# A change to a kernel

A Trainium2 kernel in raw Bass. Each change is traced through the code before it is run; then its result is given, and at the end why.

## The inputs

From the reference program:

~~~python
kernel_name = 'mk_seq_preln_d1_jaxref_r8_926a77'
_drawn_inputs = setup_inputs
def setup_inputs(seed: int=0):
    np.random.seed(seed)
    _w = jnp.asarray
    def _L0_attn_setup():
        import jax, jax.numpy as jnp
        import numpy as np
        HIDDEN = 256
        HEADS = 32
        HEAD_DIM = HIDDEN // HEADS
        MAX_POS = 64
        TABLE = 2 * MAX_POS - 1
        def _rel_bias(rel_pos, seq_len):
            pos = jnp.arange(seq_len)
            rel = pos[None, :] - pos[:, None] + (MAX_POS - 1)
            rel = jnp.clip(rel, 0, TABLE - 1)
            return rel_pos[rel].mean(axis=-1)
        key = jax.random.key(seed)
        k = jax.random.split(key, 6)
        B, S = (16, 64)
        return {'hidden_states': jax.random.normal(k[0], (B, S, HIDDEN), dtype=jnp.float32), 'wq': jax.random.normal(k[1], (HIDDEN, HIDDEN), dtype=jnp.float32) * 0.02, 'wk': jax.random.normal(k[2], (HIDDEN, HIDDEN), dtype=jnp.float32) * 0.02, 'wv': jax.random.normal(k[3], (HIDDEN, HIDDEN), dtype=jnp.float32) * 0.02, 'wo': jax.random.normal(k[4], (HIDDEN, HIDDEN), dtype=jnp.float32) * 0.02, 'rel_pos': jax.random.normal(k[5], (TABLE, HEAD_DIM), dtype=jnp.float32)}
    _L0_attn_in = _L0_attn_setup()
    def _L0_ffn_setup():
        import jax, jax.numpy as jnp
        import numpy as np
        GROUP_SIZE = 64
        def ternary_quant(w_fp32, g=GROUP_SIZE):
            w = w_fp32.astype(jnp.bfloat16)
            w_g = w.reshape(-1, g)
            scale = jnp.clip(jnp.mean(jnp.abs(w_g), axis=-1, keepdims=True), 1e-08, None)
            q = jnp.clip(jnp.round(w_g / scale), -1, 1)
            w_hat = (q * scale).reshape(w.shape)
            return w + jax.lax.stop_gradient(w_hat - w)
        def rms_norm(x):
            eps = jnp.finfo(x.dtype).eps.astype(jnp.float32)
            xf = x.astype(jnp.float32)
            inv = jax.lax.rsqrt(jnp.mean(xf * xf, axis=-1, keepdims=True) + eps)
            return (xf * inv).astype(x.dtype)
        key = jax.random.key(seed)
        k1, k2, k3 = jax.random.split(key, 3)
        B, S, D = (2, 256, 256)
        H = 4 * D
        x = jax.random.normal(k1, (B, S, D), dtype=jnp.float32).astype(jnp.bfloat16)
        w_gate_up = jax.random.normal(k2, (2 * H, D), dtype=jnp.float32) * 0.02
        w_proj = jax.random.normal(k3, (D, H), dtype=jnp.float32) * 0.02
        return {'x': x, 'w_gate_up': w_gate_up, 'w_proj': w_proj}
    _L0_ffn_in = _L0_ffn_setup()
    _d = {'L0_attn_hidden_states': _L0_attn_in['hidden_states'], 'L0_attn_wq': _L0_attn_in['wq'], 'L0_attn_wk': _L0_attn_in['wk'], 'L0_attn_wv': _L0_attn_in['wv'], 'L0_attn_wo': _L0_attn_in['wo'], 'L0_attn_rel_pos': _L0_attn_in['rel_pos'], 'L0_ffn_w_gate_up': _L0_ffn_in['w_gate_up'], 'L0_ffn_w_proj': _L0_ffn_in['w_proj']}
    _x0 = _d['L0_attn_hidden_states']
    _d['L0_attn_hidden_states'] = jax.random.normal(jax.random.fold_in(jax.random.key(seed), 1), (8, 512, 256), dtype=_x0.dtype)
    del _x0
    return _d
def setup_inputs(seed=0):
    import zlib
    import numpy as np
    out = dict(_drawn_inputs(seed))
    spreads = {}
    factors = {'L0_attn_wq': 8.0,
     'L0_attn_wk': 8.0,
     'L0_attn_wv': 8.0,
     'L0_attn_wo': 8.0,
     'L0_attn_rel_pos': 8.0}
    for name, (base, spread) in spreads.items():
        noise = np.random.default_rng([zlib.crc32(name.encode()), seed]).standard_normal(out[name].shape)
        drawn = base * np.exp(spread * noise) if base else spread * noise
        out[name] = jnp.asarray(drawn.astype(out[name].dtype))
    for name, factor in factors.items():
        out[name] = (out[name] * factor).astype(out[name].dtype)
    return out
~~~

## The kernel

This version passes the check below. Parts that the changes do not touch are left out, as marked.

~~~python
import concourse.bass as bass
from concourse import mybir
from contextlib import ExitStack
F32 = mybir.dt.float32
BF16 = mybir.dt.bfloat16
F16 = mybir.dt.float16
ALU = mybir.AluOpType
ACT = mybir.ActivationFunctionType
AX = mybir.AxisListType
P = 128
B, S, D = 8, 512, 256
H, HD = 32, 8
T = S // P
C = D // P
GH = 4
GB = H // GH
NG = B * GB
BY_DVE = GH - 1
NBUF = 4
MAX_POS = 64
TABLE = 2 * MAX_POS - 1
KB = S // 32
NEAR = 160
EXT = 1024
PARTS = 3
QK_ROWS = 6 * HD
FAR_ROWS = PARTS * KB
S_ROWS = QK_ROWS + FAR_ROWS
ALL_ROWS = S_ROWS + PARTS
VW = 2 * HD
FF = 4 * D
FT = 2 * FF // P
QG = 64
LN_EPS = 1e-5
RMS_EPS = 1.1920928955078125e-07
UP = 256.0
NT = B * T
FIRST_BANKS = (0, 1, 4, 5)
R0 = S - MAX_POS
N_GU = FT // 4
def span(eng, count, step, body):
    for u in range(step):
        body(0, u)
    with eng.Fori(1, count // step - 1) as q:
        for u in range(step):
            body(q, u)
    for u in range(step):
        body(count // step - 1, u)
def least(q, step, u, n):
    return q * step + u >= n if isinstance(q, int) else True
def below(q, step, u, n, count):
    return q * step + u + n < count if isinstance(q, int) else True
def make_link(eng, s_own):
    count = [0]
    marks = {}
    def mark(ins, what):
        count[0] += 1
        ins.then_inc(s_own, 1)
        marks[what] = count[0]
    def landed(what):
        eng.wait_ge(s_own, marks[what])
    def link(ins):
        mark(ins, "")
        landed("")
    def reset():
        eng.sem_clear(s_own)
        count[0] = 0
    return link, reset, mark, landed
def build(nc, x, wq_t, wk_t, wv_t, wo_t, rel, rel_rev, w_gu, w_p, eye, anti, hot_c, far_hi, far_lo, key_rows, out):
    with ExitStack() as ctx:
        def sb(name, shape, dt=F32):
            return ctx.enter_context(nc.sbuf_tensor(name, shape, dt))
        def scratch(name, shape, dt):
            return nc.dram_tensor(name, shape, dt).ap()
# ... lines 75 to 91 left out
        d["ps"] = ctx.enter_context(nc.psum_tensor("ps", [P, 8, S], F32))
        with ExitStack() as inner:
            d["v_all"] = inner.enter_context(nc.sbuf_tensor("v_all", [P, NG, T, GH * HD], F32))
            d["q_op"] = inner.enter_context(nc.sbuf_tensor("q_op", [P, NBUF, GH, S], BF16))
            d["k_op"] = inner.enter_context(nc.sbuf_tensor("k_op", [P, NBUF, GH, S], BF16))
            d["ops_in"] = [inner.enter_context(nc.semaphore(f"ops_in{u}")) for u in range(NBUF)]
            d["parts_out"] = [inner.enter_context(nc.semaphore(f"parts_out{a}")) for a in range(4)]
            d["rows_in"] = inner.enter_context(nc.semaphore("rows_in"))
# ... lines 100 to 103 left out
            with nc.Block() as block:
                @block.sync
                def _(sp):
                    sync(sp)
                @block.gpsimd
                def _(pool):
                    gpsimd(pool)
                @block.vector
                def _(dve):
                    vector(dve)
                @block.scalar
                def _(act):
                    scalar(act)
                @block.tensor
                def _(pe):
                    tensor(pe)
    return nc
def window(kt):
    return max(0, P * kt - 64), min(S, P * kt + P + 64)
def strip(kb):
    lo, hi = max(0, kb - 2) * 32, min(KB, kb + 3) * 32
    return lo, hi, lo - 32 * (kb - 2)
def load_operands(sp, d, g, u):
    row = 0
    for i, n in enumerate((3, 2, 1)):
        sp.dma_start(d["q_op"][row:row + HD * n, u].rearrange("r h s -> r (h s)"),
                     d["q_parts"][g, 0:n].rearrange("a (r h) s -> (a r) (h s)", h=GH)
                     ).then_inc(d["ops_in"][u], 16)
        sp.dma_start(d["k_op"][row:row + HD * n, u].rearrange("r h s -> r (h s)"),
                     d["k_parts"][g, i].rearrange("(r h) s -> r (h s)", h=GH).unsqueeze(0)
                     .broadcast_to([n, HD, GH * S])).then_inc(d["ops_in"][u], 16)
        row += HD * n
def build_projections(nc, d, x, wq_t, wk_t, wv_t, wo_t, rel, rel_rev, w_gu, w_p, eye, anti, hot_c,
                      far_hi, far_lo, key_rows):
    ps, v_all = d["ps"], d["v_all"]
    WB = 3 * D
    NQ = WB // QG
    with ExitStack() as ctx:
        def sb(name, shape, dt=F32):
            return ctx.enter_context(nc.sbuf_tensor(name, shape, dt))
        def sem(name):
            return ctx.enter_context(nc.semaphore(name))
# ... lines 146 to 155 left out
        ext_scr = nc.dram_tensor("ext_scr", [1, EXT], F32).ap()
        ext_parts_scr = nc.dram_tensor("ext_parts_scr", [PARTS, EXT], BF16).ap()
        ends_scr = nc.dram_tensor("ends_scr", [2, PARTS], F32).ap()
# ... lines 159 to 171 left out
        far_rows = sb("far_rows", [FAR_ROWS, S], BF16)
# ... lines 173 to 199 left out
        parts_ready = sem("parts_ready")
        parts_out, rows_in = d["parts_out"], d["rows_in"]
        v_done = sem("v_done")
        v_copied = sem("v_copied")
# ... lines 204 to 210 left out
        far_ready = sem("far_ready")
# ... lines 212 to 216 left out
        HALF = (EXT - P) // 4
# ... lines 218 to 226 left out
        with nc.Block() as block:
            @block.sync
            def _(sp):
                def load(q, u):
                    b = 2 * q + u
                    if least(q, 2, u, 2):
                        sp.wait_ge(xn_ready, b - 1)
                    sp.dma_start(x_sb[:, u, :, :], x[b].rearrange("(t p) d -> p t d", p=P)).then_inc(x_done[u], 16)
                def load_raw(q, u):
                    b = 2 * q + u
                    if least(q, 2, u, 2):
                        sp.wait_ge(raw_parts, 3 * (b - 1))
                    sp.dma_start(w_raw[:, u, 0:2 * D].rearrange("p (n d) -> p n d", n=2),
                                 w_gu[bass.ds(2 * P * b, 2 * P), :].rearrange("(n p) d -> p n d", p=P)
                                 ).then_inc(raw_in[u], 16)
                    sp.dma_start(w_raw[:, u, 2 * D:WB], w_p[P * u:P * u + P, bass.ds(D * q, D)]
                                 ).then_inc(raw_in[u], 16)
# ... lines 244 to 251 left out
                for dst, src in ((anti32, anti), (hot32, hot_c), (far_h, far_hi), (far_l, far_lo),
                                 (keys32, key_rows)):
                    sp.dma_start(dst[:], src).then_inc(rel_in, 16)
                load_raw(0, 1)
                def shifted_rows():
                    sp.wait_ge(ext_ready, 1)
                    sp.dma_start(ext_scr, ext[:]).then_inc(ext_out, 16)
                    sp.dma_start(ext_parts_scr.unsqueeze(0), ext_parts[:]).then_inc(ext_out, 16)
                    sp.dma_start(ends_scr.unsqueeze(0), ends[:]).then_inc(ext_out, 16)
                    sp.wait_ge(ext_out, 48)
                    sp.dma_start(toep[:], bass.AP(ext_scr.tensor, 0, [[1, P], [1, EXT - P]])).then_inc(toep_in, 16)
                    for a in range(PARTS):
                        sp.dma_start(d["near_t"][32 * a:32 * a + 32, :],
                                     bass.AP(ext_parts_scr.tensor, a * EXT + R0 - 32, [[1, 32], [1, NEAR]])
                                     ).then_inc(toep_in, 16)
                        for e in range(2):
                            sp.dma_start(end_cols[KB * a:KB * a + KB, e:e + 1],
                                         ends_scr[e:e + 1, a:a + 1].broadcast_to([KB, 1])).then_inc(toep_in, 16)
                def static_rows():
                    sp.wait_ge(far_ready, 1)
                    n = NBUF * GH
                    for op, lo, rows in ((d["q_op"], QK_ROWS, far_rows), (d["k_op"], QK_ROWS, keys)):
                        hi = lo + rows.shape[0]
                        sp.dma_start(op[lo:hi].rearrange("r u h s -> r (u h) s"),
                                     rows[:].unsqueeze(1).broadcast_to([hi - lo, n, S])).then_inc(rows_in, 16)
                def body(q, u):
                    b = 2 * q + u
                    if below(q, 2, u, 2, B):
                        load(q + 1, u)
                    if isinstance(q, int) and b >= B - 2:
                        for a in range(4):
                            sp.wait_ge(parts_out[a], 16 * PARTS)
                        load_operands(sp, d, b - (B - 2), b - (B - 2))
                    for a in range(4):
                        scr = (d["q_parts"], d["k_parts"])[a // 2]
                        g = GB * b + 4 * (a % 2)
                        sp.wait_ge(parts_ready, 4 * b + a + 1)
                        for i in range(PARTS):
                            sp.dma_start(scr[bass.ds(g, 4), i].rearrange("g r s -> g (r s)"),
                                         split[:, a, i, :]).then_inc(parts_out[a], 16)
                    if below(q, 2, u, 2, B):
                        load_raw(q + 1, u)
                    if isinstance(q, int) and b == 0:
                        shifted_rows()
                    if isinstance(q, int) and b == 1:
                        static_rows()
                span(sp, B, 2, body)
            @block.gpsimd
            def _(pool):
                link, reset, _, _ = make_link(pool, pool_own)
                nc.gpsimd.memset(consts[:, 0, :], -0.5)
                link(nc.gpsimd.memset(consts[:, 1, :], LN_EPS))
                nc.gpsimd.memset(d["bias_q"][:], 0.0).then_inc(bias_zero, 1)
                def roots(q, u):
                    pool.wait_ge(var_ready, 2 * q + u + 1)
                    link(nc.gpsimd.tensor_tensor(var_eps[:], mean_var[:, :, 1], consts[:, 1, :], ALU.add))
                    nc.gpsimd.tensor_tensor(rstd[:], var_eps[:], consts[:, 0, :], ALU.pow).then_inc(rstd_ready, 1)
                def ternary(q, u):
                    b = 2 * q + u
                    pool.wait_ge(sign_ready, b + 1)
                    if least(q, 2, u, 1):
                        pool.wait_ge(hat_ready, b)
                    link(nc.gpsimd.tensor_tensor(w_hat[:].rearrange("p (g e) -> p g e", e=QG),
                                                 w_keep[:].rearrange("p (g e) -> p g e", e=QG),
                                                 w_scale[:].unsqueeze(2).broadcast_to([P, NQ, QG]), ALU.mult))
                    link(nc.gpsimd.tensor_tensor(w_dif[:], w_hat[:], w_bf[:, u], ALU.subtract))
                    nc.gpsimd.tensor_tensor(d["w_hat_gu"][:, bass.ds(2 * b, 2), :],
                                            w_bf[:, u, 0:2 * D].rearrange("p (n d) -> p n d", n=2),
                                            w_dif[:, 0:2 * D].rearrange("p (n d) -> p n d", n=2), ALU.add)
                    nc.gpsimd.tensor_tensor(d["w_hat_p"][:, u, bass.ds(D * q, D)], w_bf[:, u, 2 * D:WB],
                                            w_dif[:, 2 * D:WB], ALU.add).then_inc(hat_ready, 1)
                roots(0, 0)
                def body(q, u):
                    reset()
                    if below(q, 2, u, 1, B):
                        roots(q + u, 1 - u)
                    ternary(q, u)
                span(pool, B, 2, body)
            @block.vector
            def _(dve):
                link, reset, mark, landed = make_link(dve, own)
                def moments(q, u):
                    b = 2 * q + u
                    if least(q, 2, u, 1):
                        dve.wait_ge(xn_ready, b)
                    dve.wait_ge(x_done[u], 16 * q + 16)
                    for t in range(T):
                        last = nc.vector.bn_stats(stats[:, t, :], x_sb[:, u, t, :])
                    link(last)
# ... lines 341 to 362 left out
                def far_bias():
                    dve.wait_ge(id_in, 16)
                    nc.vector.tensor_copy(d["id_16"][:], d["id32"][:])
                    nc.vector.tensor_copy(d["hot"][:], hot32[:])
                    nc.vector.tensor_copy(keys[:], keys32[:])
                    nc.vector.tensor_copy(d["id_bf"][:], d["id32"][:])
                    dve.wait_ge(toep_in, n_toep)
                    link(nc.vector.tensor_scalar(far_h[:], far_h[:], end_cols[:, 0:1], None, ALU.mult))
                    nc.vector.scalar_tensor_tensor(out=far_rows[:], in0=far_l[:], scalar=end_cols[:, 1:2],
                                                   in1=far_h[:], op0=ALU.mult, op1=ALU.add).then_inc(far_ready, 1)
                def g3(a):
                    return a.rearrange("p (g e) -> p g e", e=QG)
                def col(a):
                    return a.unsqueeze(2).broadcast_to([P, NQ, QG])
                def split_qk(q, u, a, step):
                    v, gain = a % 2, (HD ** -0.5, 1.0)[a // 2]
                    if step == 0:
                        dve.wait_ge(head_part, 4 * (2 * q + u) + a + 1)
                        mark(nc.vector.scalar_tensor_tensor(out=rest[:, v, :], in0=ps[:, 2 + a, :], scalar=gain,
                                                            in1=split[:, a, 0, :], op0=ALU.mult,
                                                            op1=ALU.subtract), "rest")
                    elif step == 1:
                        landed("rest")
                        mark(nc.vector.tensor_copy(split[:, a, 1, :], rest[:, v, :]), "second part")
                    else:
                        landed("second part")
                        nc.vector.tensor_tensor(split[:, a, 2, :], rest[:, v, :], split[:, a, 1, :],
                                                ALU.subtract).then_inc(parts_ready, 1)
# ... lines 391 to 405 left out
                    elif step == 3:
                        landed("edge")
                        mark(nc.vector.tensor_tensor(g3(w_big[:]), g3(w_abs[:]), col(w_edge[:]), ALU.is_gt), "big")
                    else:
                        landed("big")
                        nc.vector.tensor_tensor(w_keep[:], w_big[:], w_sgn[:], ALU.mult).then_inc(sign_ready, 1)
                moments(0, 0)
                norm(0, 0)
                bias_means()
                def body(q, u):
                    if not (isinstance(q, int) and q == 0 and u == 0):
                        reset()
                    more = below(q, 2, u, 1, B)
                    if more:
                        moments(q + u, 1 - u)
                    if least(q, 2, u, 1):
                        dve.wait_ge(parts_ready, 4 * (2 * q + u))
                    if more:
                        step_of_signs = lambda step: signs(q, u, step)
                    else:
                        step_of_signs = lambda step: None
                        for step in range(5):
                            signs(q, u, step)
                    split_qk(q, u, 0, 0)
                    step_of_signs(0)
                    split_qk(q, u, 0, 1)
                    step_of_signs(1)
                    split_qk(q, u, 0, 2)
                    if more:
                        norm(q + u, 1 - u)
                    split_qk(q, u, 1, 0)
                    step_of_signs(2)
                    split_qk(q, u, 1, 1)
                    step_of_signs(3)
                    split_qk(q, u, 1, 2)
                    dve.wait_ge(parts_ready, 4 * (2 * q + u) + 1)
                    split_qk(q, u, 2, 0)
                    step_of_signs(4)
                    split_qk(q, u, 2, 1)
                    dve.wait_ge(parts_ready, 4 * (2 * q + u) + 2)
                    split_qk(q, u, 3, 0)
                    split_qk(q, u, 2, 2)
                    split_qk(q, u, 3, 1)
                    split_qk(q, u, 3, 2)
                    if isinstance(q, int) and 2 * q + u == 1:
                        far_bias()
                span(dve, B, 2, body)
                dve.wait_ge(v_copied, T * B)
                nc.vector.memset(ps[:, 6, :], 0.0)
            @block.scalar
            def _(act):
                def copy_T(q, u):
                    b = 2 * q + u
                    for c in range(C):
                        act.wait_ge(xT_done, 2 * b + c + 1)
                        nc.scalar.copy(xnT[:, u, c, :], ps[:, c, :]).then_inc(xT_copied, 1)
                def raw(q, u):
                    b = 2 * q + u
                    act.wait_ge(raw_in[u], 32 * q + 32)
                    if least(q, 2, u, 1):
                        act.wait_ge(sign_ready, b)
                    if least(q, 2, u, 2):
                        act.wait_ge(hat_ready, b - 1)
                    nc.scalar.copy(w_bf[:, u], w_raw[:, u, :]).then_inc(raw_parts, 1)
                    nc.scalar.activation(w_abs[:], w_raw[:, u, :], ACT.Abs).then_inc(raw_parts, 1)
                    nc.scalar.activation(w_sgn[:], w_raw[:, u, :], ACT.Sign).then_inc(raw_parts, 1)
                def bias_rows(step):
                    left, middle, right = slice(0, R0), slice(R0, R0 + TABLE), slice(R0 + TABLE, EXT)
                    if step == 0:
                        act.wait_ge(beta_ready, 1)
                        nc.scalar.copy(ext[:, left], beta[:, 0, 0:1].broadcast_to([1, R0]))
                        nc.scalar.copy(ext[:, middle], beta[:, 0, :])
                        nc.scalar.copy(ext[:, right], beta[:, 0, TABLE - 1:TABLE].broadcast_to([1, EXT - R0 - TABLE]))
                    elif step == 1:
                        nc.scalar.copy(ext_parts[:, :, left], beta_parts[:, :, 0:1].broadcast_to([1, PARTS, R0]))
                    elif step == 2:
                        nc.scalar.copy(ext_parts[:, :, middle], beta_parts[:])
                        nc.scalar.copy(ext_parts[:, :, right],
                                       beta_parts[:, :, TABLE - 1:TABLE].broadcast_to([1, PARTS, EXT - R0 - TABLE]))
                    else:
                        nc.scalar.copy(ends[:, 0, :], beta_parts[:, :, 0])
                        nc.scalar.copy(ends[:, 1, :], beta_parts[:, :, TABLE - 1]).then_inc(ext_ready, 1)
                def turned_table():
                    for n in range(4):
                        act.wait_ge(flip_done, n // 2 + 1)
                        nc.scalar.copy(toepf[:, HALF * n:HALF * n + HALF],
                                       ps[:, 6 + n % 2, D:D + HALF]).then_inc(flip_copied, 1)
                def near_bias(first):
                    act.wait_ge(flip_copied, 4)
# ... lines 495 to 502 left out
                def body(q, u):
                    b = 2 * q + u
                    for a in range(4):
                        act.wait_ge(qk_done, 4 * b + a + 1)
                        if least(q, 2, u, 1):
                            act.wait_ge(parts_out[a], 16 * PARTS * b)
                        nc.scalar.activation(split[:, a, 0, :], ps[:, 2 + a, :], ACT.Copy,
                                             scale=(HD ** -0.5, 1.0)[a // 2]).then_inc(head_part, 1)
                        if isinstance(q, int) and b == 0:
                            bias_rows(a)
                        if isinstance(q, int) and b == B - 1:
                            near_bias(4 * a)
                    if below(q, 2, u, 1, B):
                        copy_T(q + u, 1 - u)
                    for t in range(T):
                        act.wait_ge(v_done, 4 * b + t + 1)
                        nc.scalar.copy(v_all[:, bass.ds(GB * b, GB), t, :],
                                       ps[:, 6 + t % 2, 0:D].rearrange("p (g c) -> p g c", g=GB)).then_inc(v_copied, 1)
                    if isinstance(q, int) and b == B - 2:
                        turned_table()
                    if below(q, 2, u, 1, B):
                        raw(q + u, 1 - u)
                span(act, B, 2, body)
            @block.tensor
            def _(pe):
# ... lines 528 to 530 left out
                def body(q, u):
                    b = 2 * q + u
                    pe.wait_ge(xT_copied, 2 * b + 2)
                    for a in range(4):
                        w = d[("wq", "wk")[a // 2]]
                        if least(q, 2, u, 1):
                            pe.wait_ge(parts_ready, 4 * b + a - 3)
                        for c in range(C):
                            last = nc.tensor.matmul(ps[:, 2 + a, :], w[:, c, P * (a % 2):P * (a % 2) + P],
                                                    xnT[:, u, c, :], start=(c == 0), stop=(c == C - 1))
                        last.then_inc(qk_done, 1)
                    if below(q, 2, u, 1, B):
                        transposes(pe, q + u, 1 - u)
                    if isinstance(q, int) and b == B - 1:
                        pe.wait_ge(flip_copied, 4)
                    for t in range(T):
                        if least(q, 2, u, 1) or t >= 2:
                            pe.wait_ge(v_copied, 4 * b + t - 1)
                        for c in range(C):
                            last = nc.tensor.matmul(ps[:, 6 + t % 2, 0:D], xnT[:, u, c, P * t:P * t + P],
                                                    d["wv"][:, c, :], start=(c == 0), stop=(c == C - 1))
                        last.then_inc(v_done, 1)
                    if isinstance(q, int) and b == B - 2:
                        pe.wait_ge(toep_in, n_toep)
                        pe.wait_ge(rel_in, 16 * 7)
                        pe.wait_ge(v_copied, 4 * b + 4)
                        for n in range(4):
                            if n == 2:
                                pe.wait_ge(flip_copied, 2)
                            last = nc.tensor.matmul(ps[:, 6 + n % 2, D:D + HALF], anti32[:],
                                                    toep[:, HALF * n:HALF * n + HALF], start=True, stop=True)
                            if n % 2:
                                last.then_inc(flip_done, 1)
                span(pe, B, 2, body)
def ahead(q, u, n):
    return q + (u + n) // NBUF, (u + n) % NBUF
def feed_forward(nc, d, x, out, ctx):
    ps, w_guT, w_pT = d["ps"], d["w_guT"], d["w_pT"]
    NF = FF // P
    def sb(name, shape, dt=F32):
        return ctx.enter_context(nc.sbuf_tensor(name, shape, dt))
    def sem(name):
        return ctx.enter_context(nc.semaphore(name))
# ... lines 574 to 624 left out
    def sync(sp):
        def load(q, u):
            if least(q, 4, u, 4):
                sp.wait_ge(y_ready, 4 * q + u - 3)
            for c in range(C):
                heads = d["ctx_scr"][bass.ds(H * q + (H // C) * c, H // C)]
                sp.dma_start(cT[:, u, c, :], heads[:, :, P * u:P * u + P]).then_inc(in_done[u], 16)
                inv = d["inv_scr"][bass.ds(H * q + (H // C) * c, H // C), P * u:P * u + P]
                sp.dma_start(inv_sums[:, u, c, :], inv.unsqueeze(1).broadcast_to([H // C, HD, P])
                             ).then_inc(in_done[u], 16)
            sp.dma_start(xr[:, u, :], x[q, P * u:P * u + P, :]).then_inc(in_done[u], 16)
        def store(q, u):
            sp.wait_ge(o_ready, 4 * q + u + 1)
            sp.dma_start(out[q, P * u:P * u + P, :], o_sb[:, u % 2, :]).then_inc(o_out[u % 2], 16)
        def first_load(u):
            load(0, u)
        def others(all_stored):
            def body(q, u):
                if below(q, 4, u, 4, NT):
                    if not isinstance(q, int):
                        all_stored()
                    load(q + 1, u)
                if least(q, 4, u, 2):
                    store(*ahead(q, u, -2))
            span(sp, NT, 4, body)
            for n in (-2, -1):
                store(NT // 4 - 1, 4 + n)
            for v in range(2):
                sp.wait_ge(o_out[v], 16 * NT // 2)
        return first_load, others
    def gpsimd(pool):
        link, reset, _, _ = make_link(pool, pool_own)
        def constant(i):
            return consts[:, i:i + 1]
        for i, value in enumerate((-0.5, LN_EPS, RMS_EPS, UP)):
            last = nc.gpsimd.memset(constant(i), value)
        link(last)
        def layer_root(q, u):
            pool.wait_ge(var_ready, 4 * q + u + 1)
            link(nc.gpsimd.tensor_tensor(var_eps[:], mean_var[:, u % 2, 1:2], constant(1), ALU.add))
            link(nc.gpsimd.tensor_tensor(root[:], var_eps[:], constant(0), ALU.pow))
            nc.gpsimd.tensor_tensor(rstd[:, u % 2:u % 2 + 1], root[:], constant(3),
                                    ALU.mult).then_inc(rstd_ready, 1)
        def rms_root(q, u):
            v = u % 2
            pool.wait_ge(sq_done, 4 * q + u + 1)
            link(nc.gpsimd.tensor_tensor(ms_eps[:], sq_sum[:, v:v + 1], constant(2), ALU.add))
            nc.gpsimd.tensor_tensor(inv[:, v:v + 1], ms_eps[:], constant(0), ALU.pow).then_inc(inv_ready, 1)
        layer_root(0, 0)
        layer_root(0, 1)
        def body(q, u):
            reset()
            if below(q, 4, u, 2, NT):
                layer_root(*ahead(q, u, 2))
            rms_root(q, u)
        span(pool, NT, 4, body)
    def vector(dve):
        link, reset, _, _ = make_link(dve, own)
        def context(q, u):
            dve.wait_ge(in_done[u], 80 * q + 80)
            nc.vector.tensor_tensor(cT[:, u], cT[:, u], inv_sums[:, u], ALU.mult).then_inc(c_ready, 1)
        def moments(q, u):
            t = 4 * q + u
            dve.wait_ge(wo_done, t + 1)
            nc.vector.tensor_tensor(y[:, u, :], wo_ps, xr[:, u, :], ALU.add).then_inc(y_ready, 1)
            dve.wait_ge(y_ready, t + 1)
            link(nc.vector.bn_stats(stats[:], y[:, u, :]))
            nc.vector.bn_aggr(mean_var[:, u % 2, :], stats[:]).then_inc(var_ready, 1)
# ... lines 693 to 704 left out
        def hidden(q, u):
            t, v = 4 * q + u, u % 2
            dve.wait_ge(silu_done, t + 1)
            dve.wait_ge(up_done, t + 1)
            nc.vector.tensor_tensor(hh[:, v, :], sil[:], ps[:, 4:6, :].rearrange("p b s -> p (b s)"),
                                    ALU.mult).then_inc(h_ready, 1)
        def low_part(q, u):
            t, v = 4 * q + u, u % 2
            dve.wait_ge(hi_ready, t + 1)
            if least(q, 4, u, 2):
                dve.wait_ge(ht_done, 2 * t - 2)
            nc.vector.scalar_tensor_tensor(out=h_lo[:, v, :], in0=hh[:, v, :], scalar=inv[:, v:v + 1],
                                           in1=h_hi[:, v, :], op0=ALU.mult,
                                           op1=ALU.subtract).then_inc(lo_ready, 1)
        def finish(q, u):
            t, v = 4 * q + u, u % 2
            dve.wait_ge(down_done, t + 1)
            if least(q, 4, u, 2):
                dve.wait_ge(o_out[v], 16 * (2 * q + u // 2))
            nc.vector.scalar_tensor_tensor(out=o_sb[:, v, :], in0=down_ps, scalar=1.0 / UP,
                                           in1=y[:, u, :], op0=ALU.mult, op1=ALU.add).then_inc(o_ready, 1)
# ... lines 726 to 736 left out
        def others(last_inverses):
            def body(q, u):
                reset()
                hidden(q, u)
                if isinstance(q, int) and 4 * q + u == 0:
                    last_inverses()
                if below(q, 4, u, 2, NT):
                    moments(*ahead(q, u, 2))
                if below(q, 4, u, 3, NT):
                    context(*ahead(q, u, 3))
                if below(q, 4, u, 2, NT):
                    norm(*ahead(q, u, 2))
                if least(q, 4, u, 1):
                    finish(*ahead(q, u, -1))
                low_part(q, u)
            span(dve, NT, 4, body)
            finish(NT // 4 - 1, 3)
        return first_norms, others
    def scalar(act):
        def copy_x(q, u):
            t = 4 * q + u
            act.wait_ge(xt_done, t + 1)
            if least(q, 4, u, 2):
                act.wait_ge(up_done, t - 1)
            nc.scalar.copy(x_T[:, u % 2], x_ps).then_inc(xt_copied, 1)
        def copy_h(q, u):
            t = 4 * q + u
            for a in range(2):
                act.wait_ge(ht_done, 2 * t + a + 1)
                if a == 0 and least(q, 4, u, 1):
                    act.wait_ge(down_done, t)
                nc.scalar.copy(h_T[:, a], h_ps[a]).then_inc(ht_copied, 1)
        def first_copy():
            copy_x(0, 0)
        def others():
            def body(q, u):
                t, v = 4 * q + u, u % 2
                act.wait_ge(gate_done, t + 1)
                if least(q, 4, u, 1):
                    act.wait_ge(h_ready, t)
                nc.scalar.activation(sil[:], ps[:, 2:4, :].rearrange("p b s -> p (b s)"), ACT.Silu,
                                     scale=1.0 / UP).then_inc(silu_done, 1)
                if below(q, 4, u, 1, NT):
                    copy_x(*ahead(q, u, 1))
                if least(q, 4, u, 1):
                    copy_h(*ahead(q, u, -1))
                act.wait_ge(h_ready, t + 1)
                nc.scalar.activation(squares[:], hh[:, v, :], ACT.Square, scale=1.0 / (UP * FF ** 0.5),
                                     accum_out=sq_sum[:, v:v + 1]).then_inc(sq_done, 1)
                act.wait_ge(inv_ready, t + 1)
                if least(q, 4, u, 2):
                    act.wait_ge(ht_done, 2 * t - 3)
                nc.scalar.activation(h_hi[:, v, :], hh[:, v, :], ACT.Identity,
                                     scale=inv[:, v:v + 1]).then_inc(hi_ready, 1)
# ... lines 791 to 793 left out
    def tensor(pe):
# ... lines 795 to 836 left out
        def down(q, u):
            t = 4 * q + u
            if least(q, 4, u, 1):
                pe.wait_ge(o_ready, t)
            if below(q, 4, u, 2, NT):
                pe.wait_ge(xt_copied, t + 3)
            for a in range(2):
# ... lines 844 to 848 left out
        def first_products(step):
            if step < 2:
                project(0, step)
            else:
                transpose_x(0, 0)
        def others(banks_free):
            def body(q, u):
                gate_up(q, u)
                if below(q, 4, u, 1, NT):
                    transpose_x(*ahead(q, u, 1))
                if isinstance(q, int) and 4 * q + u == 1:
                    banks_free()
                if least(q, 4, u, 1):
                    transpose_h(*ahead(q, u, -1))
                if below(q, 4, u, 2, NT):
                    project(*ahead(q, u, 2))
                if least(q, 4, u, 1):
                    down(*ahead(q, u, -1))
            span(pe, NT, 4, body)
            transpose_h(NT // 4 - 1, 3)
            down(NT // 4 - 1, 3)
        return first_products, others
    return sync, gpsimd, vector, scalar, tensor
def attention(nc, d, ctx, next_stage):
    ps, v_all, bias_q, hot, near_t = d["ps"], d["v_all"], d["bias_q"], d["hot"], d["near_t"]
    def sb(name, shape, dt=F32):
        return ctx.enter_context(nc.sbuf_tensor(name, shape, dt))
    def sem(name):
        return ctx.enter_context(nc.semaphore(name))
    q_op, k_op = d["q_op"], d["k_op"]
    v_st = sb("v_st", [P, 2, T, GH, VW])
    probs = sb("probs", [P, 2, GH, S])
    row_max = sb("row_max", [P, 2, GH * T])
    max_rest = sb("max_rest", [P, GH * T])
    bias_k = sb("bias_k", [P, T, 2 * P])
    max_parts = sb("max_parts", [P, 2, PARTS * GH * T], BF16)
    max_rows = sb("max_rows", [PARTS * GH * T, 2, P], BF16)
    ctx_sb = sb("ctx_sb", [P, 2, S])
    ops_in = d["ops_in"]
    s_done = [sem("s_done0"), sem("s_done1")]
    s_maxed = sem("s_maxed")
    own = sem("attn_own")
    maxp_ready = sem("maxp_ready")
    maxT_done = sem("maxT_done")
    maxr_ready = sem("maxr_ready")
    max_in = [sem("max_in0"), sem("max_in1")]
    st_done = sem("st_done")
    exp_done = sem("exp_done")
    ones_ready = sem("ones_ready")
    bias_done = sem("bias_done")
    bias_copied = sem("bias_copied")
    raw_done = sem("raw_done")
    near_added = sem("near_added")
    v_ready = sem("v_ready")
    pv_done = sem("pv_done")
    ctx_ready = sem("ctx_ready")
    ctx_out = [sem("ctx_out0"), sem("ctx_out1")]
    qk_used = sem("qk_used")
    hat_T = sem("hat_T")
    hat_copied = sem("hat_copied")
    sums_in = [sem("sums_in0"), sem("sums_in1")]
    inv_ready = sem("row_inv_ready")
    inv_out = [sem("inv_out0"), sem("inv_out1")]
    sums_sb = sb("sums_sb", [P, 2, GH * S // P])
    inv_sb = sb("inv_sb", [P, 2, GH * S // P])
    ff_sync, ff_gpsimd, ff_vector, ff_scalar, ff_tensor = next_stage
    def sync(sp):
        first_load, feed_forward_others = ff_sync(sp)
        def load(q, u):
            g = NBUF * q + u
            sp.wait_ge(qk_used, g - NBUF + 1)
            load_operands(sp, d, g, u)
        def max_in_rows(q, u):
            g = NBUF * q + u
            sp.wait_ge(maxr_ready, g + 1)
            n = GH * T
            for a in range(PARTS):
                sp.dma_start(q_op[S_ROWS + a:S_ROWS + a + 1, u].rearrange("a h (t s) -> a (h t) s", s=P),
                             max_rows[n * a:n * a + n, u % 2, :]).then_inc(max_in[u % 2], 16)
        def store(q, u):
            g = NBUF * q + u
            sp.wait_ge(ctx_ready, g + 1)
            def context_out(h):
                sp.dma_start(d["ctx_scr"][GH * g + h], ctx_sb[32 * h:32 * h + HD, u % 2, :]
                             ).then_inc(ctx_out[u % 2], 16)
            context_out(0)
            if least(q, NBUF, u, 2):
                sp.wait_ge(inv_ready, g - 1)
            for h in range(GH):
                sp.dma_start(sums_sb[32 * h:32 * h + 32, u % 2, :],
                             ctx_sb[32 * h + HD:32 * h + HD + 1, u % 2, :]).then_inc(sums_in[u % 2], 16)
            for h in range(1, GH):
                context_out(h)
        def store_inv(q, u):
            g = NBUF * q + u
            sp.wait_ge(inv_ready, g + 1)
            sp.dma_start(d["inv_scr"][bass.ds(GH * g, GH)].rearrange("h (p s) -> (h p) s", s=GH * S // P),
                         inv_sb[:, u % 2, :]).then_inc(inv_out[u % 2], 16)
        load_operands(sp, d, 2, 2)
        max_in_rows(0, 0)
        def body(q, u):
            if isinstance(q, int) and NBUF * q + u == 0:
                load_operands(sp, d, NBUF - 1, NBUF - 1)
                for a in range(4):
                    sp.wait_ge(d["parts_out"][a], 16 * PARTS * B)
            elif below(q, NBUF, u, 3, NG):
                load(*ahead(q, u, 3))
            last_maxima = isinstance(q, int) and NBUF * q + u == NG - 2
            if last_maxima:
                max_in_rows(*ahead(q, u, 1))
            if least(q, NBUF, u, 1):
                store(*ahead(q, u, -1))
            if below(q, NBUF, u, 1, NG) and not last_maxima:
                max_in_rows(*ahead(q, u, 1))
            if least(q, NBUF, u, 2):
                store_inv(*ahead(q, u, -2))
            if isinstance(q, int) and q > 0:
                for v in range(2):
                    sp.wait_ge(ctx_out[v], 16 * GH * GB // 2)
                    sp.wait_ge(inv_out[v], 16 * GB // 2)
                first_load(u)
        span(sp, NG, NBUF, body)
        store(NG // NBUF - 1, NBUF - 1)
        store_inv(NG // NBUF - 1, NBUF - 2)
        store_inv(NG // NBUF - 1, NBUF - 1)
        def all_stored():
            for v in range(2):
                sp.wait_ge(inv_out[v], 16 * NG // 2)
                sp.wait_ge(ctx_out[v], 16 * GH * NG // 2)
        feed_forward_others(all_stored)
    def gpsimd(pool):
        nc.gpsimd.memset(bias_k[:], 0.0)
        nc.gpsimd.memset(v_st[:], 1.0).then_inc(ones_ready, 1)
        pool.wait_ge(ones_ready, 1)
        def stage_values(q, u):
            g = NBUF * q + u
            if least(q, NBUF, u, 2):
                pool.wait_ge(pv_done, T * (g - 1))
            nc.gpsimd.tensor_copy(v_st[:, u % 2, :, :, 0:HD].rearrange("p t h e -> p (t h) e"),
                                  v_all[:, g, :, :].rearrange("p t (h e) -> p (t h) e", h=GH)
                                  ).then_inc(v_ready, 1)
        stage_values(0, 0)
        def body(q, u):
            if below(q, NBUF, u, 1, NG):
                stage_values(*ahead(q, u, 1))
        span(pool, NG, NBUF, body)
        ff_gpsimd(pool)
    def vector(dve):
        link, reset, _, _ = make_link(dve, own)
        def split_max(q, u, step):
            g = NBUF * q + u
            n = GH * T
            part = [max_parts[:, u % 2, n * a:n * a + n] for a in range(PARTS)]
            if step == 0:
                reset()
                dve.wait_ge(s_maxed, GH * T * (g + 1))
                if least(q, NBUF, u, 1):
                    dve.wait_ge(maxp_ready, g)
                if least(q, NBUF, u, 2):
                    dve.wait_ge(maxT_done, g - 1)
                nc.vector.tensor_scalar(part[0], row_max[:, u % 2, :], -1.0, None, ALU.mult).then_inc(own, 1)
            elif step == 1:
                dve.wait_ge(own, 1)
                nc.vector.scalar_tensor_tensor(out=max_rest[:], in0=row_max[:, u % 2, :], scalar=-1.0,
                                               in1=part[0], op0=ALU.mult, op1=ALU.subtract).then_inc(own, 1)
            elif step == 2:
                dve.wait_ge(own, 2)
                nc.vector.tensor_copy(part[1], max_rest[:]).then_inc(own, 1)
            else:
                dve.wait_ge(own, 3)
                nc.vector.tensor_tensor(part[2], max_rest[:], part[1], ALU.subtract).then_inc(maxp_ready, 1)
        def invert(q, u):
            dve.wait_ge(sums_in[u % 2], 16 * GH * (2 * q + u // 2 + 1))
            if least(q, NBUF, u, 2):
                dve.wait_ge(inv_out[u % 2], 16 * (2 * q + u // 2))
            nc.vector.reciprocal(inv_sb[:, u % 2, :], sums_sb[:, u % 2, :]).then_inc(inv_ready, 1)
        def near_bias(q, u, kt):
            lo, hi = window(kt)
            dve.wait_ge(raw_done, T * (NBUF * q + u) + kt + 1)
            near = ps[:, 2 + BY_DVE, lo:hi]
            nc.vector.tensor_tensor(near, near, bias_k[:, kt, 0:hi - lo], ALU.add).then_inc(near_added, 1)
        def maxima(q, u, first=False):
            v = u % 2
            if least(q, NBUF, u, 1):
                dve.sem_clear(s_done[1 - v])
            for i in range(GH * T):
                dve.wait_ge(s_done[v], i + 1)
                bank = FIRST_BANKS[i % 4] if first else i % 2
                last = nc.vector.tensor_tensor_reduce(out=ps[:, bank, :], in0=ps[:, bank, :],
                                                      in1=bias_q[:, i % T, :], scale=1.0, scalar=-3.0e38,
                                                      op0=ALU.add, op1=ALU.max,
                                                      accum_out=row_max[:, v, i:i + 1])
                last.then_inc(s_maxed, 1)
                if i % T == 0 and not first:
                    near_bias(*ahead(q, u, -2), i // T)
                if i in (1, 2, 3, 4) and least(q, NBUF, u, 1):
                    split_max(*ahead(q, u, -1), i - 1)
                if i == 8 and least(q, NBUF, u, 4):
                    invert(*ahead(q, u, -4))
        maxima(0, 0, first=True)
        maxima(0, 1, first=True)
        dve.wait_ge(bias_copied, 1)
        def body(q, u):
            if below(q, NBUF, u, 2, NG):
                maxima(*ahead(q, u, 2))
            else:
                if NBUF * q + u == NG - 2:
                    for step in range(4):
                        split_max(NG // NBUF - 1, NBUF - 1, step)
                if NBUF * q + u == NG - 1:
                    invert(q, 0)
                    invert(q, 1)
                    first_norms(0)
                for kt in range(T):
                    near_bias(q, u, kt)
                    if NBUF * q + u == NG - 1 and kt >= 1:
                        first_norms(kt)
        first_norms, feed_forward_others = ff_vector(dve)
        span(dve, NG, NBUF, body)
        invert(NG // NBUF - 1, 2)
        feed_forward_others(lambda: invert(NG // NBUF - 1, 3))
    def scalar(act):
        def copy_max(q, u):
            g = NBUF * q + u
            act.wait_ge(maxT_done, g + 1)
            if least(q, NBUF, u, 2):
                act.wait_ge(max_in[u % 2], 16 * PARTS * (2 * q + u // 2))
            nc.scalar.copy(max_rows[:, u % 2, :], ps[0:PARTS * GH * T, 7, 0:P]).then_inc(maxr_ready, 1)
        def copy_ctx(q, u):
            g = NBUF * q + u
            act.wait_ge(pv_done, T * (g + 1))
            if least(q, NBUF, u, 2):
                act.wait_ge(ctx_out[u % 2], 16 * GH * (2 * q + u // 2))
                act.wait_ge(sums_in[u % 2], 16 * GH * (2 * q + u // 2))
            nc.scalar.copy(ctx_sb[:, u % 2, :], ps[:, 6, :]).then_inc(ctx_ready, 1)
        act.wait_ge(ones_ready, 1)
        for kt in range(T):
            act.wait_ge(bias_done, kt // 2 + 1)
            for j in range(4):
                lo, hi, _ = strip(4 * kt + j)
                off = lo - window(kt)[0]
                last = nc.scalar.copy(bias_k[32 * j:32 * j + 32, kt, off:off + hi - lo],
                                      ps[32 * j:32 * j + 32, 2 + kt // 2,
                                         2 * P * (kt % 2) + off:2 * P * (kt % 2) + off + hi - lo])
        last.then_inc(bias_copied, 1)
        for n in range(N_GU + C):
            act.wait_ge(hat_T, n + 1)
            bank = ps[:, 2 + n % 2, :].bitcast(BF16)
            if n < N_GU:
                dst = d["w_guT"][:, :, 4 * P * n:4 * P * n + 4 * P].rearrange("p c (a i) -> p c a i", a=4)
                for c in range(C):
                    last = nc.scalar.copy(dst[:, c], bank.rearrange("p (a c i) -> p c a i", c=C, i=P)[:, c])
                last.then_inc(hat_copied, 1)
            else:
                nc.scalar.copy(d["w_pT"][:, :, P * (n - N_GU):P * (n - N_GU) + P],
                               bank.rearrange("p (j i) -> p j i", i=P)).then_inc(hat_copied, 1)
        copy_max(0, 0)
        def body(q, u):
            g = NBUF * q + u
            for kt in range(T):
                for pair in range(2):
                    act.wait_ge(st_done, 8 * g + 2 * kt + pair + 1)
                    if pair == 1:
                        act.wait_ge(near_added, T * g + kt + 1)
                    if pair == 0 and (least(q, NBUF, u, 1) or kt >= 2):
                        act.wait_ge(pv_done, T * g + kt - 1)
                    bank = 2 + 2 * pair
                    nc.scalar.activation(probs[:, kt % 2, 2 * pair:2 * pair + 2, :],
                                         ps[:, bank:bank + 2, :], ACT.Exp).then_inc(exp_done, 1)
                if kt == 0 and least(q, NBUF, u, 1):
                    copy_ctx(*ahead(q, u, -1))
                if kt == 1 and below(q, NBUF, u, 1, NG):
                    copy_max(*ahead(q, u, 1))
        span(act, NG, NBUF, body)
        first_copy, feed_forward_others = ff_scalar(act)
        first_copy()
        copy_ctx(NG // NBUF - 1, NBUF - 1)
        feed_forward_others()
    def tensor(pe):
        def weights_T(n, part):
# ... lines 1129 to 1152 left out
        def max_T(q, u):
            g = NBUF * q + u
            pe.wait_ge(maxp_ready, g + 1)
            if least(q, NBUF, u, 1):
                pe.wait_ge(maxr_ready, g)
            nc.tensor.matmul(ps[0:PARTS * GH * T, 7, 0:P], max_parts[:, u % 2, :], d["id_bf"][:],
                             start=True, stop=True).then_inc(maxT_done, 1)
        def shifted(q, u, kt, pair, between):
# ... lines 1161 to 1163 left out
            if least(q, NBUF, u, 1) or kt >= 1:
                pe.wait_ge(exp_done, 8 * g + 2 * kt + pair - 1)
            if isinstance(q, int) and g == 0 and kt == 0 and pair == 1:
                pe.wait_ge(s_maxed, 2 * GH * T)
            for h in (2 * pair + 1, 2 * pair):
# ... lines 1169 to 1185 left out
        def values(q, u, kt):
# ... lines 1187 to 1196 left out
            last.then_inc(pv_done, 1)
        pe.wait_ge(d["rows_in"], 32)
        for kt in range(T):
            for j in range(4):
# ... lines 1201 to 1217 left out
        def body(q, u):
            more = below(q, NBUF, u, 2, NG)
            for kt in range(T):
                def score(i):
                    if more:
                        scores(*ahead(q, u, 2), 4 * kt + i)
                for pair in range(2):
                    shifted(q, u, kt, pair, lambda: score(pair))
                score(2)
                if kt >= 1:
                    values(q, u, kt - 1)
                elif least(q, NBUF, u, 1):
                    values(*ahead(q, u, -1), T - 1)
                score(3)
                if kt == 1 and below(q, NBUF, u, 1, NG):
                    max_T(*ahead(q, u, 1))
                if kt >= 1 and isinstance(q, int) and NBUF * q + u == NG - 1:
                    if kt == 1:
                        pe.wait_ge(s_maxed, GH * T * NG)
                    first_products(kt - 1)
# ... lines 1238 to 1240 left out
        def banks_free():
            pe.wait_ge(ctx_ready, NG)
            pe.wait_ge(maxr_ready, NG)
        feed_forward_others(banks_free)
    return sync, gpsimd, vector, scalar, tensor
def kernel(**inputs):
# ... lines 1247 to 1251 left out
    def regroup(w):
        return np.ascontiguousarray(w.T.reshape(D, GB, GH, HD).transpose(0, 1, 3, 2).reshape(D, D))
    rel = a["L0_attn_rel_pos"]
    blk = np.arange(KB)
    row_kb = np.tile(blk, PARTS)
# ... lines 1257 to 1269 left out
    arrays["hot_c"] = np.tile(np.eye(32, dtype=f32)[::-1], (PARTS, 1))
# ... lines 1271 to 1275 left out
    aps = [nc.dram_tensor(f"in_{n}", v.shape, F32, kind="ExternalInput").ap() for n, v in arrays.items()]
    out = nc.dram_tensor("out_0", (B, S, D), F32, kind="ExternalOutput").ap()
# ... lines 1278 to 1281 left out
~~~

## The check

Each version is built for the chip and then run in the instruction-level simulator with its race detector on. The run must end, and the outputs must be finite and agree with the reference within bounds. A version can fail by a data race, a semaphore race, a deadlock, NaN or inf, wrong values, a read of memory that it has not written, or a refusal by the build. The simulator fills memory that was never written with NaN and refuses most reads of bytes that still belong to an earlier tile. The race detector takes semaphore waits and drains, with what follows from them, as order. Queue order serves between TensorE's matmuls and transposes, except in the row-tile case below; on another engine it does not order a compute instruction's write after an earlier compute instruction's read, whatever the distance. It also counts as data races, when nothing orders them, two engines on one PSUM bank and 32-partition quadrant, reads included; two matmuls from different row tiles of one tiling mode into one bank and quadrant; and two Pool instructions in which different Q7 cores both read or both write the same 16 partitions, the cores being counted from each operand's start partition. A wait on an engine's compute instruction covers its earlier compute instructions. Most reads of SBUF or PSUM bytes last written under another tensor's name are refused, padding included.

## Change 1, to the kernel above

~~~diff
--- before.py
+++ after.py
@@ -293,7 +293,7 @@
                         load_raw(q + 1, u)
                     if isinstance(q, int) and b == 0:
                         shifted_rows()
-                    if isinstance(q, int) and b == 1:
+                    if isinstance(q, int) and b == B - 2:
                         static_rows()
                 span(sp, B, 2, body)
             @block.gpsimd
@@ -447,7 +447,7 @@
                     split_qk(q, u, 2, 2)
                     split_qk(q, u, 3, 1)
                     split_qk(q, u, 3, 2)
-                    if isinstance(q, int) and 2 * q + u == 1:
+                    if isinstance(q, int) and 2 * q + u == B - 2:
                         far_bias()
                 span(dve, B, 2, body)
                 dve.wait_ge(v_copied, T * B)
@@ -912,6 +912,10 @@
     sums_sb = sb("sums_sb", [P, 2, GH * S // P])
     inv_sb = sb("inv_sb", [P, 2, GH * S // P])
     ff_sync, ff_gpsimd, ff_vector, ff_scalar, ff_tensor = next_stage
+    def projections_read(eng):
+        for a in range(4):
+            eng.wait_ge(d["parts_out"][a], 16 * PARTS * B)
+        eng.wait_ge(d["rows_in"], 32)
     def sync(sp):
         first_load, feed_forward_others = ff_sync(sp)
         def load(q, u):
@@ -945,20 +949,16 @@
             sp.dma_start(d["inv_scr"][bass.ds(GH * g, GH)].rearrange("h (p s) -> (h p) s", s=GH * S // P),
                          inv_sb[:, u % 2, :]).then_inc(inv_out[u % 2], 16)
         load_operands(sp, d, 2, 2)
+        projections_read(sp)
         max_in_rows(0, 0)
         def body(q, u):
             if isinstance(q, int) and NBUF * q + u == 0:
                 load_operands(sp, d, NBUF - 1, NBUF - 1)
-                for a in range(4):
-                    sp.wait_ge(d["parts_out"][a], 16 * PARTS * B)
             elif below(q, NBUF, u, 3, NG):
                 load(*ahead(q, u, 3))
-            last_maxima = isinstance(q, int) and NBUF * q + u == NG - 2
-            if last_maxima:
-                max_in_rows(*ahead(q, u, 1))
             if least(q, NBUF, u, 1):
                 store(*ahead(q, u, -1))
-            if below(q, NBUF, u, 1, NG) and not last_maxima:
+            if below(q, NBUF, u, 1, NG):
                 max_in_rows(*ahead(q, u, 1))
             if least(q, NBUF, u, 2):
                 store_inv(*ahead(q, u, -2))
@@ -977,6 +977,7 @@
                 sp.wait_ge(ctx_out[v], 16 * GH * NG // 2)
         feed_forward_others(all_stored)
     def gpsimd(pool):
+        projections_read(pool)
         nc.gpsimd.memset(bias_k[:], 0.0)
         nc.gpsimd.memset(v_st[:], 1.0).then_inc(ones_ready, 1)
         pool.wait_ge(ones_ready, 1)
@@ -1045,6 +1046,7 @@
                     split_max(*ahead(q, u, -1), i - 1)
                 if i == 8 and least(q, NBUF, u, 4):
                     invert(*ahead(q, u, -4))
+        projections_read(dve)
         maxima(0, 0, first=True)
         maxima(0, 1, first=True)
         dve.wait_ge(bias_copied, 1)
@@ -1081,6 +1083,7 @@
                 act.wait_ge(ctx_out[u % 2], 16 * GH * (2 * q + u // 2))
                 act.wait_ge(sums_in[u % 2], 16 * GH * (2 * q + u // 2))
             nc.scalar.copy(ctx_sb[:, u % 2, :], ps[:, 6, :]).then_inc(ctx_ready, 1)
+        projections_read(act)
         act.wait_ge(ones_ready, 1)
         for kt in range(T):
             act.wait_ge(bias_done, kt // 2 + 1)
~~~

### Trace

1. The diff, in order.
- Sync, projections: `static_rows()` moves from b == 1 to b == B - 2 = 6. It touches q_op/k_op rows 48 and up, far_rows, keys, far_ready and rows_in.
- Vector, projections: `far_bias()` moves from 2q+u == 1 to 6. It touches id_16, hot, keys, id_bf, far_h, far_rows, own and far_ready.
- New `projections_read(eng)`: four waits `parts_out[a] >= 16*3*8 = 384` and `rows_in >= 32`.
- Sync, attention: that call is added before `max_in_rows(0, 0)`, and the four parts_out waits in trip 0 go.
- The `last_maxima` special case goes, so at g = 62 the store of 61 comes before `max_in_rows` of 63.
- gpsimd, vector and scalar get the call before their first attention instructions.

2. Are the moved calls still emitted, once each? `span(eng, B, 2, body)` traces (0,0), (0,1), the loop for q = 1..2, then (3,0) and (3,1). b = 6 is (3,0) with q a Python int, so `isinstance(q, int) and b == B - 2` holds exactly once. far_ready receives 1 and rows_in receives 2*16 = 32, and both counts match their waits.

3. Does sync at b = 6 hang on `sp.wait_ge(far_ready, 1)`? The Vector engine must finish trip 6 without anything sync issues later.
- `moments` of 7 waits x_done[1] >= 16*3+16 = 64. Loads 1, 3, 5 and 7 give 64, and load 7 is issued in sync trip 5.
- `split_qk` waits head_part up to 28. ScalarE in trip 6 waits parts_out[a] >= 48*6 = 288, which sync trips 0 to 5 supply.
- raw(6) runs in ScalarE trip 5, from a load issued in sync trip 4. raw(7) needs the load from trip 5.
- `far_bias` waits id_in and toep_in; the toep_in transfers come from `shifted_rows` in trip 0.

None of these needs sync past its trip-6 wait. TensorE and ScalarE at b = 6 (`toep_in`, `flip_done`) do not name far_ready either. The insides of norm, signs and transposes are partly left out; the printed waits form no cycle.

4. Does the own counter survive the move? Trip 6 has more = True. The last mark in `split_qk` is "second part" for a = 3, and step 2 of that call waits it. `far_bias` then does one link, which increments and waits. Trip 7 begins with `reset()`, so the clear follows a met wait. Trip 1 now ends on the same landed mark, and the clear in the loop's first trip also follows a met wait. The counts restart from zero in both places.

5. Could a reader now be ahead of the writer of the moved products? keys is copied before the `scalar_tensor_tensor` that increments far_ready, and a wait on it covers the earlier Vector instructions. far_h is written in place with a link before it is read. hot, id_16 and id_bf are written before that same increment. TensorE in attention starts with `pe.wait_ge(d["rows_in"], 32)`, which follows the row transfers and, through far_ready, those copies. TensorE's projection transposes and ScalarE's `near_bias` body are left out, and no printed line shows them reading these tensors.

6. Do the static rows collide with operand loads? `load_operands(sp, d, 0, 0)` at b = 6 writes rows 0..47: 24, then 16, then 8. `static_rows` starts at QK_ROWS = 48. far_rows has 3*16 = 48 rows, so q_op gets 48..95 and the maxima rows are 96..98. These row sets are disjoint. The k_op rows from keys also start at 48. The Trainium skill's DMA page says one queue does not order two DMAs, so disjointness is what matters here. For the scores, rows_in and ops_in are separate counts.

7. The late transfers read far_rows and keys, whose SBUF is freed when the projections scope ends and may hold attention tensors. Which writer could overtake them?
- Pool: `memset(bias_k)` and `memset(v_st)` now follow `projections_read(pool)`.
- Vector: `maxima(0, 0, first=True)` writes row_max after `projections_read(dve)`.
- ScalarE: its first bias_k copy follows `projections_read(act)`.
- Sync: `load_operands(sp, d, 2, 2)` precedes the waits, but it writes q_op and k_op, which the outer scope owns. Its writes into sums_sb, ctx_scr and the feed-forward tensors come later.
- TensorE writes PSUM only.

The late reads are therefore closed for every printed SBUF writer. The feed-forward factories are called after these waits on Pool, Vector and ScalarE. `ff_sync(sp)` precedes them, but its visible part only defines functions, and first_load runs in the last four trips.

8. Can the new waits be met by the wrong increments? Each parts_out[a] gets 3 DMAs of 16 per batch over 8 batches = 384, the full total. rows_in's total is 32. Each wait asks for everything, so no partial mix can satisfy it, as the skill's DMA page requires for completion. No printed line clears either semaphore. Several engines may wait on them without changing them.

9. Does `projections_read(sp)` wait on anything still unissued? All 12 split transfers per batch and both row transfers were issued in the projection block. `load_operands(3, 3)` in trip 0 now follows the waits. It reads parts of group 3, which belongs to batch 0, so it is better ordered than before.

10. At g = 62, does `store` of 61 before `max_in_rows` of 63 form a cycle? The store waits ctx_ready >= 62 and inv_ready >= 60.
- inv_ready: maxima of 63 runs in Vector trip 61, and at i == 8 it inverts 59, giving 60.
- ctx_ready: ScalarE trip 62 at kt = 0 runs `copy_ctx` of 61. It needs pv_done 4*62 = 248, from TensorE's `values` of 61, kt 3, in trip 62, and the first exponentials of 62.
- Those need near_added 249. Vector trip 62 does `split_max` of 63 and then `near_bias(62, 0)`.
- The maxima rows of 62 were issued in sync trip 61.

None of these waits for rows of 63. `copy_max` of 63 is at kt = 1, after `copy_ctx` of 61, so the store's producer comes before the row copy's producer in ScalarE order.

11. What remains behind them? `store_inv` of 60 waits inv_ready 61, from `invert(q, 0)` in Vector trip 63. Sync has already issued the rows of 63 by then. `invert(q, 1)` for 61 needs sums_in[1] = 64*31; the store of 61 completes that. It also needs inv_out[1] = 16*30, supplied through `store_inv` of 59 in trip 61. The tail drains.

12. Does the later row copy endanger its buffers? It writes row 96.. of slot 3 after load(63), which waited qk_used >= 60. The max_rows slot 1 has no later `copy_max`. Moving the transfer later removes no order: TensorE's printed `max_T` relies on maxr_ready, and the wait inside `shifted` is left out but the max_in[1] total is unchanged.

13. Weighing: no fault was found. The riskiest new access is the late DMA read of far_rows and keys against attention's first SBUF writes. It is closed by `eng.wait_ge(d["rows_in"], 32)` on Pool, Vector, ScalarE and sync. The far_ready wait and the g = 62 reordering both resolve without a cycle. The forecast is that the version passes; the remaining doubt is in the left-out lines.

Verdict before the run: it passes the check (chance of passing: 88 in 100).

### Result

The version passed the check.

## Why change 1 passed

A near version failed with a data race:

~~~text
RaceCondition: Single-core race (core 0)
WRITE(bias_k) without proper synchronization with prior op READ(far_rows) that updates rows_in to 16, but this WRITE only waited on rows_in >= 0. The prior op is SDMA packets on HWDGE queue of SP (qSPDynamicHW) engines 0,1,2,3,4,5,6,7,8,9,10,11,12,13,14,15 (#139 on engine 0).
Prior Instruction I-323 :  SP DMACopy wait:S[far_ready]>=1 out=[dt.bfloat16@q_op_set+393216:[[8192, 48], [512, 16], [1, 512]]] in=[dt.bfloat16@far_rows_set:[[512, 48], [0, 16], [1, 512]]] queue=qSPDynamicHW mode=Copy oob_is_err=True cce_op=AluOpType.bypass single_packet=False ant_dge_precooked=False  update:S[rows_in]+=16
[cut]
~~~

From that version to this one:

~~~diff
--- before.py
+++ after.py
@@ -913,4 +913,8 @@
     inv_sb = sb("inv_sb", [P, 2, GH * S // P])
     ff_sync, ff_gpsimd, ff_vector, ff_scalar, ff_tensor = next_stage
+    def projections_read(eng):
+        for a in range(4):
+            eng.wait_ge(d["parts_out"][a], 16 * PARTS * B)
+        eng.wait_ge(d["rows_in"], 32)
     def sync(sp):
         first_load, feed_forward_others = ff_sync(sp)
@@ -946,18 +950,14 @@
                          inv_sb[:, u % 2, :]).then_inc(inv_out[u % 2], 16)
         load_operands(sp, d, 2, 2)
+        projections_read(sp)
         max_in_rows(0, 0)
         def body(q, u):
             if isinstance(q, int) and NBUF * q + u == 0:
                 load_operands(sp, d, NBUF - 1, NBUF - 1)
-                for a in range(4):
-                    sp.wait_ge(d["parts_out"][a], 16 * PARTS * B)
             elif below(q, NBUF, u, 3, NG):
                 load(*ahead(q, u, 3))
-            last_maxima = isinstance(q, int) and NBUF * q + u == NG - 2
-            if last_maxima:
-                max_in_rows(*ahead(q, u, 1))
             if least(q, NBUF, u, 1):
                 store(*ahead(q, u, -1))
-            if below(q, NBUF, u, 1, NG) and not last_maxima:
+            if below(q, NBUF, u, 1, NG):
                 max_in_rows(*ahead(q, u, 1))
             if least(q, NBUF, u, 2):
@@ -978,4 +978,5 @@
         feed_forward_others(all_stored)
     def gpsimd(pool):
+        projections_read(pool)
         nc.gpsimd.memset(bias_k[:], 0.0)
         nc.gpsimd.memset(v_st[:], 1.0).then_inc(ones_ready, 1)
@@ -1046,4 +1047,5 @@
                 if i == 8 and least(q, NBUF, u, 4):
                     invert(*ahead(q, u, -4))
+        projections_read(dve)
         maxima(0, 0, first=True)
         maxima(0, 1, first=True)
@@ -1082,4 +1084,5 @@
                 act.wait_ge(sums_in[u % 2], 16 * GH * (2 * q + u // 2))
             nc.scalar.copy(ctx_sb[:, u % 2, :], ps[:, 6, :]).then_inc(ctx_ready, 1)
+        projections_read(act)
         act.wait_ge(ones_ready, 1)
         for kt in range(T):
~~~

The easiest break was SBUF reuse. Both row transfers of `static_rows()` read `far_rows` and `keys`, now at b = 6, near the end of the projections. `bias_k` belongs to the next stage. The near version had the move but no `projections_read`. Its message pairs WRITE(bias_k) with READ(far_rows), the q_op transfer, and says the write had waited on `rows_in >= 0`. The write is likely Pool's `nc.gpsimd.memset(bias_k[:], 0.0)`.

This version puts `projections_read(pool)` before that memset; its `eng.wait_ge(d["rows_in"], 32)` asks for both 16-step increments. TensorE's own `rows_in` wait gave Pool no order. The Vector and ScalarE calls likewise stand before those engines' first writes of the stage. The sync call stands after `load_operands(sp, d, 2, 2)`, which writes only q_op and k_op, and before sync's later transfers. No run shows a fault without each of these three calls.

The rule comes from the message and the check: a compute engine's write over bytes that an SP DMA reads needs a wait that covers that DMA. The Trainium skill's DMA page adds that only the full count means all the data landed.

In the starting kernel the same memset stood without such a wait. What protected it was likely the early issue at b = 1, with later transfers on the same queue whose completions were waited. No printed run shows that chain.

The moved wait on `far_ready` and the earlier store at g = 62 form no cycle: `copy_ctx` of 61 precedes `copy_max` of 63.

On a chip. No chip run of this version is shown, and a pass in the simulator leaves that open.

The trace in hindsight. The forecast was right. Step 7 decided it: it asked which attention write could overtake the late reads of far_rows and keys, and put the `projections_read` calls before the first SBUF writes of Pool, Vector and ScalarE. The near version's message names the same pair. The recount agrees: 384 and 32 in step 8, 60, 248 and 249 in step 10, 64*31 and 16*30 in step 11. Steps 3, 5 and 12 leaned in part on left-out lines: norm, signs and transposes; the unseen readers of hot, id_16 and id_bf; the max_in wait in `shifted`. The pass settles these for the simulator only.

To carry over. When a DMA that reads a scoped SBUF tensor is moved close to the end of that scope, check that each engine writing the reused bytes first has an order after the DMA's full semaphore count; a wait on another engine gives no such order unless something links the two.
